# A change to a kernel

A Trainium2 kernel in raw Bass. Each change is traced through the code before it is run; then its result is given, and at the end why.

## The inputs

From the reference program:

~~~python
kernel_name = 'mk_cond_seq_d1_seqx_r2_b22e02'
~~~

The reference program's inputs, by name, type and shape:

~~~text
x: float32 [2, 2048, 576]
cond_1152: float32 [2, 576]
L0_cond_W_qkv: float32 [576, 1728]
L0_cond_b_qkv: float32 [1728]
L0_cond_W_proj: float32 [576, 576]
L0_cond_b_proj: float32 [576]
L0_cond_W_fc1: float32 [576, 2304]
L0_cond_b_fc1: float32 [2304]
L0_cond_W_fc2: float32 [2304, 576]
L0_cond_b_fc2: float32 [576]
L0_cond_W_ada: float32 [576, 3456]
L0_cond_b_ada: float32 [3456]
~~~

## The kernel

This version passes the check below. Parts that the changes do not touch are left out, as marked.

~~~python
from contextlib import ExitStack
import numpy as np
import concourse.bass as bass
from concourse import mybir
F = mybir.dt.float32
R = mybir.dt.float32r
ALU = mybir.AluOpType
ACT = mybir.ActivationFunctionType
AX = mybir.AxisListType
B = 2
L = 2048
C = 576
# ... lines 13 to 43 left out
class Scope:
    def __init__(self, nc, ctx, tag, top, side="left"):
        self.nc, self.ctx, self.tag, self.top, self.side = nc, ctx, tag, top, side
    def sb(self, name, shape, dt=F):
        return self.ctx.enter_context(self.nc.sbuf_tensor(f"{self.tag}_{name}", shape, dt, side=self.side))
    def ps(self, name, shape):
        return self.ctx.enter_context(self.nc.psum_tensor(f"{self.tag}_{name}", shape, F))
# ... lines 51 to 167 left out
        e.activation(self.tf, self.src, ACT.Identity, bias=self.bias)
# ... lines 169 to 252 left out
def program(nc, x, cond, W_qkv, b_qkv, W_proj, b_proj, W_fc1, b_fc1, W_fc2, b_fc2, W_ada, b_ada, out):
# ... lines 254 to 270 left out
    with ExitStack() as top:
        P = Scope(nc, top, "g", top)
        ident = P.sb("ident", [128, 128])
# ... lines 274 to 277 left out
        with ExitStack() as late:
            with ExitStack() as both:
# ... lines 280 to 289 left out
                with ExitStack() as ctx:
                    tile = phase_qkv(nc, Scope(nc, ctx, "a", top), ident, adaT, eps, bq, sc, qs0, ks0, qb0, hh0, lo0,
# ... lines 292 to 303 left out
                with ExitStack() as last:
                    W = Prefetch(Scope(nc, last, "w", top), stg, gt, [w0, w1], ah0, al0)
                    with ExitStack() as ctx:
                        rest = phase_attention(nc, Scope(nc, ctx, "b", top), W, tile, ident, qs0, ks0, qb0, k1, mx,
# ... lines 308 to 310 left out
                    with ExitStack() as ctx:
                        phase_proj(nc, Scope(nc, ctx, "c", top), W, rest, first, N, ident, ks0, adaT, eps, xf, ot, sm, rm,
# ... lines 313 to 316 left out
def phase_qkv(nc, A, ident, adaT, eps, bq, sc, qs0, ks0, qb0, hh0, lo0, mx, gd, xf, cond, W_ada,
# ... lines 318 to 357 left out
    s_cond, s_ident, s_cz = A.sem("cond"), A.sem("ident"), A.sem("cz")
# ... lines 359 to 526 left out
    def tensor(e):
        def prepare(c, n):
# ... lines 529 to 535 left out
            for t in range(4):
                ins = e.transpose(pt[i % 2][:, t * 128:t * 128 + 128], xn[:, t, kt * 128:kt * 128 + 128], ident[:, :])
            ins.then_inc(s_tp, 1)
        def modulation(vi, p):
# ... lines 540 to 552 left out
            elif p == 9 and v in (3, 4):
                e.wait_ge(s_row, 3 * vi + 3)
                for kt in range(KT):
                    ins = e.transpose(sp[0][:, kt * 2:kt * 2 + 2], row[:, kt * 128:kt * 128 + 128], ident[0:2, 0:2])
# ... lines 557 to 569 left out
        def max_rows():
            e.wait_ge(s_nm, 1)
            e.wait_ge(s_mx, 4 * UQ)
            e.transpose(sp[0][0:4, 0:128], nm[:, :], ident[:, :]).then_inc(s_mt, 1)
# ... lines 574 to 584 left out
            ins.then_inc(s_mm, 1)
        def first_products():
            pairs = [passes_t(wh, wl, wm, wr, hh[0], lo[0], slice(2 * C + u % 2 * HALF, 2 * C + (u % 2 + 1) * HALF),
                              slice(u // 2 * 128, u // 2 * 128 + 128)) for u in range(4)]
            for kt in range(KT):
                if kt == 0:
                    idle(8)
                e.wait_ge(s_hh, kt + 1)
                e.wait_ge(s_vhi, kt + 1)
                e.wait_ge(s_vlo, kt + 1)
                if kt == 4:
                    e.wait_ge(s_lo, KT)
                for u in range(4):
                    for k in (3 * kt, 3 * kt + 1):
                        w, a = pairs[u][k]
                        ins = e.matmul(pm[u][:, 0:HALF], w, a, start=k == 0, stop=k == 13)
                    if kt == KT - 1:
                        ins.then_inc(s_mm, 1)
                if kt < 3:
                    prepare(0, 7 + kt)
                if kt < 4:
                    e.wait_ge(s_lo, kt + 1)
                    for u in range(4):
                        w, a = pairs[u][3 * kt + 2]
                        e.matmul(pm[u][:, 0:HALF], w, a, start=False, stop=False)
        def idle(n):
            for _ in range(n):
                e.transpose(sp[1][:, 0:128], ident[:, :], ident[:, :])
        def first_modulation():
            for kt in range(KT):
                if kt == 1:
                    idle(12)
                n = 128 if kt < 4 else 65
                e.wait_ge(s_wq[kt], 16 if kt < 4 else 32)
                for j in (0, 2, 1, 3):
                    r = 64 * (j // 2)
                    ins = e.matmul(pm[j][r:r + 2, 0:HALF], sc[0:n, kt, :], wa0[kt][0:n, j * HALF:(j + 1) * HALF],
                                   start=kt == 0, stop=kt == KT - 1)
            ins.then_inc(s_am0, 1)
        def turn_modulation():
            e.wait_ge(s_row0, 7)
            for kt in range(KT):
                ins = e.transpose(sp[0][:, kt * 66:kt * 66 + 66], row0[:, kt * 128:kt * 128 + 128], ident[0:66, 0:66])
            ins.then_inc(s_am0, 1)
        e.wait_ge(s_ident, 2)
        idle(8)
        e.wait_ge(s_cond, 16)
        for kt in range(KT):
            ins = e.transpose(cT[:, kt, :], row[:, kt * 128:kt * 128 + 128], ident[0:2, 0:2])
        ins.then_inc(s_ct, 1)
        idle(8)
        e.wait_ge(s_sc, 5)
        first_modulation()
        e.wait_ge(s_ident, 3)
        for n in range(7):
            prepare(0, n)
        turn_modulation()
        for c in range(NCH):
            h, l = hh[c % 2], lo[c % 2]
            for k, (kind, n) in enumerate(steps(c)):
                if kind == "qk":
                    vi, p = mod_step(c, n)
                    if vi is not None:
                        modulation(vi, p)
                for m in maxima(c, kind, n):
                    score_max(m)
                if (c, kind, n) == (NCH - 1, "qk", 5):
                    max_rows()
                if (c, kind, n) == (0, "v", 0):
                    first_products()
                elif (c, kind, n) == (0, "v", 1):
                    pass
                elif kind == "qk":
                    product(c, 8 + n, passes(wh, wl, wm, wr, h, l, slice(n * 128, n * 128 + 128), slice(0, CH)),
                            pm[(c * UN + 8 + n) % 4][:, :])
                else:
                    for n2 in range(2):
                        u = 2 * n + n2
                        product(c, u, passes_t(wh, wl, wm, wr, h, l, slice(2 * C + n2 * HALF, 2 * C + (n2 + 1) * HALF),
                                               slice(n * 128, n * 128 + 128)), pm[(c * UN + u) % 4][:, 0:HALF])
# ... lines 665 to 670 stand in the diff
            if n < 2:
                e.wait_ge(s_x[i], 16 * (c // 2 + 1))
                if c:
                    e.wait_ge(s_tp, KT * c)
                for t in range(2 * n, 2 * n + 2):
                    for g in range(2):
                        e.bn_stats(st[:, t, g, :], xin[i][:, t, g * HALF:(g + 1) * HALF]).then_inc(s_bn, 1)
            if n == 1:
                for t in range(4):
                    e.wait_ge(s_bn, 8 * c + 2 * t + 2)
                    e.bn_aggr(mv[:, t, :], st[:, t, :, :]).then_inc(s_st, 1)
                e.wait_ge(s_sd, c + 1)
                e.reciprocal(rs[:, :], sd[:, :]).then_inc(s_rs, 1)
            elif n in (2, 3):
                e.wait_ge(s_rs, c + 1)
                for t in range(2 * n - 4, 2 * n - 2):
                    for a, z, d in ((0, C, 0), (512, C, C)):
                        ins = e.tensor_scalar(xn[:, t, d:d + z - a], xin[i][:, t, a:z], mv[:, t, 0:1], rs[:, t:t + 1],
                                              ALU.subtract, ALU.mult)
                if n == 3:
                    ins.then_inc(s_xn, 1)
            elif 5 <= n < 10:
                kt = n - 5
                k = c * KT + kt
                j = k % 2
                e.wait_ge(s_hf, k + 1)
                if c > 1:
                    e.wait_ge(s_mm, UN * (c - 1))
                if k > 2:
                    e.tensor_copy(hh[i][:, kt, :], hf[j][:, :]).then_inc(s_hh, 1)
                e.wait_ge(s_hh, k + 1)
                if kt < 4:
                    e.tensor_tensor(lo[i][:, kt, :], hf[j][:, :], hh[i][:, kt, :].bitcast(F), ALU.subtract).then_inc(
                        s_lo, 1)
                else:
                    e.tensor_tensor(hh[i][64:128, kt, :], hf[j][64:128, :], hh[i][64:128, kt, :].bitcast(F),
                                    ALU.subtract).then_inc(s_lo, 1)
        def modulation(vi, p):
            v = VS[vi]
            if p == 3:
                e.wait_ge(s_am, vi + 1)
                e.wait_ge(s_bad, 32 * (vi + 1))
                if vi == 1:
                    e.wait_ge(s_gd, 16)
                elif vi > 1:
                    e.wait_ge(s_tr, vi - 1)
                for j in range(2):
                    e.tensor_tensor(row[:, j * HALF:(j + 1) * HALF], sp[j][64 * j:64 * j + 2, 0:HALF],
                                    bad[:, j * HALF:(j + 1) * HALF], ALU.add).then_inc(s_row, 1)
                e.wait_ge(s_row, 3 * vi + 2)
                e.tensor_copy(row[:, C:640], row[:, 512:C]).then_inc(s_row, 1)
            elif p == 9 and v in (3, 4):
                e.wait_ge(s_tr, vi)
                e.tensor_scalar(adaT[:, v, :, :].rearrange("p k b -> p (k b)"), sp[0][:, 0:10],
                                1.0 if v == 4 else 0.0, None, ALU.add).then_inc(s_ad, 1)
        def first_modulation():
            e.wait_ge(s_am0, 1)
            e.wait_ge(s_row0, 1)
            for j in range(2):
                e.tensor_copy(row0[0:2, j * HALF:(j + 1) * HALF], pm[j][0:2, 0:HALF]).then_inc(s_row0, 1)
            e.tensor_copy(row0[0:2, C:640], pm[1][0:2, HALF - 64:HALF]).then_inc(s_row0, 1)
            e.wait_ge(s_am0, 2)
            turned = sp[0][:, 0:66 * KT].rearrange("p (k r) -> p k r", r=66)
            for v in range(2):
                e.tensor_scalar(adaT[:, v, :, :], turned[:, :, 64 * v:64 * v + 2], 1.0 if v else 0.0, None,
                                ALU.add).then_inc(s_row0, 1)
        e.memset(row[:, C:640], 0.0).then_inc(s_cz, 1)
        e.memset(eps[:, :], EPS).then_inc(s_cz, 1)
        e.memset(row0[:, :], 0.0).then_inc(s_row0, 1)
        e.wait_ge(s_sc, 1)
        e.tensor_scalar(e1[:, :, :], ex[:, :, :], 1.0, None, ALU.add).then_inc(s_sc, 1)
        e.wait_ge(s_sc, 2)
        e.reciprocal(rc[:, :, :], e1[:, :, :]).then_inc(s_sc, 1)
        e.wait_ge(s_sc, 3)
        e.wait_ge(s_ct, 1)
        e.tensor_tensor(sc[:, :, :], cT[:, :, :], rc[:, :, :], ALU.mult).then_inc(s_sc, 1)
        e.wait_ge(s_sc, 4)
        e.memset(sc[64:65, 4, :], 1.0).then_inc(s_sc, 1)
        for n in range(5):
            prepare(0, n)
# ... lines 751 to 850 left out
    def gpsimd(e):
        def ones(i):
            e.memset(vx[i][:, :, :, D:D + 1].rearrange("p h t o -> p (h t) o"), 1.0).then_inc(s_on, 1)
        e.memset(ident[:, :], 0.0).then_inc(s_ident, 1)
        e.wait_ge(s_ident, 1)
        e.affine_select(out=ident[:, :], in_=ident[:, :], compare_op=ALU.not_equal, fill=1.0, base=0,
# ... lines 857 to 874 left out
def phase_attention(nc, A, W, tile, ident, qs0, ks0, qb0, k1, mx, gd, md, W_proj, b_proj, xf, qkh, qkl, vd,
# ... lines 876 to 894 left out
    ring = [A.ps(f"st{i}", [128, 512]) for i in range(3)]
    op = A.ps("op", [128, 512])
    ring += [A.ps(f"st{i}", [128, 512]) for i in range(3, 7)]
# ... lines 898 to 909 left out
    for hb in range(NHB + 1):
        s = Step()
        s.hb, s.last = hb, None
        s.b = hb // 2 if hb % 2 == 0 else None
        s.late = plan[-1].last if plan else 1
        s.units, s.scores = [], []
        for kind in ("mx", "st", "st", "mx"):
            if kind == "st" and hb < NHB:
                x = 4 * hb + 2 * len(s.scores)
# ... lines 919 to 926 left out
        s.now = hb - 1 if hb else None
        s.block = (hb - 5) // 4 if hb > 4 and hb % 4 == 1 else None
        s.sums = (hb - 7) // 4 if hb > 6 and hb % 4 == 3 else None
        s.summed = (hb - 11) // 4 if hb > 10 and hb % 4 == 3 else None
        s.inverse = (hb - 12) // 4 if hb > 11 and hb % 4 == 0 else None
        s.inverted = (hb - 14) // 4 if hb > 13 and hb % 4 == 2 else None
        s.divide = (hb - 16) // 4 if hb > 15 and hb % 4 == 0 else None
        s.over = (hb - 17) // 4 if hb > 16 and hb % 4 == 1 else None
        plan.append(s)
    def bank(k):
        return ring[k % 7]
# ... lines 938 to 958 left out
    def sync(e):
# ... lines 960 to 989 left out
        for s in plan:
            i, kt = weight(s.b)
            if i is not None:
                if i == 1 and kt < 2:
                    e.wait_ge(W.w[0].lo, KT)
                W.w[i].load(e, kt, W.stg, W_proj)
            if s.late is not None:
                max_rows(s.late)
            if s.inverse is not None:
                W.inverse_out(e, s.inverse, rm)
            if s.hb < NHB:
                h, r = divmod(s.hb, 16)
                if r == 0 and h + 1 < NH:
                    load(h + 1, rows_a, qa, ka, s_qa)
                if r == 8 and h + 1 < NH:
                    load(h + 1, rows_b, qb, kb, s_qb)
                if r == 4 and h + 1 < NH:
                    load_v(h + 1)
            if s.over is not None:
                W.store(e, s.over, ot)
            if s.block is not None:
                W.sums_out(e, s.block, sm)
            if s.sums is not None:
                W.sums_in(e, s.sums, sm)
            if s.inverted is not None:
                W.inverse_in(e, s.inverted, rm)
            if s.b == LAST - 2:
                for i in range(2):
                    e.wait_ge(s_o[i], 16 * NBLK // 4)
                W.load_tokens(e, 0, W.oi, ot)
            elif s.b == LAST + 1:
                W.load_x(e, 0, W.x1, xf)
        e.wait_ge(s_qa, 128 * (NH - 1))
        e.wait_ge(s_qb, 128 * (NH - 1))
        for i in range(NB):
            e.wait_ge(s_m[i], 64 * (4 * NH // NB - 1 + i))
        for i in range(2):
            e.wait_ge(s_v[i], 16 * NH // 2)
        e.wait_ge(W.s_a[0], 48)
        e.wait_ge(W.s_x[0], 16)
        e.wait_ge(W.s_bc, 64)
        e.wait_ge(W.s_sr, 16 * (NBLK - 1))
        e.wait_ge(W.s_rb, 16 * (NBLK - 3))
        for w in W.w:
            w.loaded(e)
    def tensor(e):
        def score_max(n, *slots):
            h, k = divmod(n, 32)
            q, c, i = k // 2, k % 2, h % NB
            queries, keys = slice(q * 128, q * 128 + 128), slice(c * 512, c * 512 + 512)
            if k == 0:
                loaded(e, h, s_qa)
            for a in range(2):
                r = slice(64 * a, 64 * a + D)
                bank_free(e, slots[a])
                e.matmul(bank(slots[a])[:, :], qa[i][r, queries], ka[i][r, keys], start=True, stop=True).then_inc(s_s, 1)
        def scores_t(x, *slots):
            h, p, j = x // 64, x // 16, x % 16 // 2
            i = h % NB
            if j == 0:
                loaded(e, h, s_qb)
                rows_there(e, p)
            keys, queries = slice(j * 128, j * 128 + 128), slice(p % 4 * 512, p % 4 * 512 + 512)
            for a in range(2):
                r = slice(64 * a, 64 * a + 64)
                bank_free(e, slots[a])
                e.matmul(bank(slots[a])[:, :], ka[i][r, keys], qa[i][r, queries], start=True, stop=False)
            for a in range(2):
                r = slice(64 * a, 64 * a + ROWS)
                e.matmul(bank(slots[a])[:, :], kb[i][r, keys], qb[i][r, queries], start=False, stop=True).then_inc(s_st, 1)
        def products(g):
            h, blk, j = g // 32, g // 8, g % 8
            if g % 32 == 0:
                e.wait_ge(s_v[h % 2], 16 * (h // 2 + 1))
            if g == 0:
                e.wait_ge(tile.s_tf, NCH * NF)
            elif j == 0:
                e.wait_ge(s_oa, 2 * blk)
            e.wait_ge(s_p, 2 * g + 2)
            for a in range(2):
# ... lines 1070 to 1082 stand in the diff
    def vector(e):
        def score_max(n, *slots):
            p, k = n // UQ, n % 32
            if p > 4:
                e.wait_ge(s_nm, p - 3)
            m, c = 2 * (n - THERE), k % 2
            for a in (0, 1) if c else (1, 0):
                src = bank(slots[a])[:, :]
                if c or a:
                    e.wait_ge(s_s, m + a + 1)
                else:
                    e.wait_ge(s_cp, m // 4 + 1)
                    src = early[:, :]
                col = 2 * c + a
                e.tensor_reduce(mx[:, k // 2, col:col + 1], src, AX.X, ALU.max).then_inc(s_mx, 1)
        def row_max(p):
            e.wait_ge(s_nm, p)
            if p > 1:
                e.wait_ge(s_mx, 2 * (UQ * (p + 1) - THERE))
                e.wait_ge(s_mt, p - 1)
            q = p % 4 * 4
            e.tensor_reduce(nm[:, 0:4], mx[:, q:q + 4, :], AX.X, ALU.max, negate=True).then_inc(s_nm, 1)
            e.wait_ge(s_nm, p + 1)
            if p > 1:
                e.wait_ge(s_mh, 2 * p - 2)
            e.transpose(nt[:, :], nm[:, :]).then_inc(s_mt, 1)
            e.wait_ge(s_mt, p)
            rows_there(e, p - 1)
            e.tensor_copy(mh[:, :], nt[:, :]).then_inc(s_mh, 1)
            e.wait_ge(s_mh, 2 * p - 1)
            e.tensor_tensor(ml[:, :], nt[:, :], mh[:, :].bitcast(F), ALU.subtract).then_inc(s_mh, 1)
        e.memset(nm[:, :], 0.0).then_inc(s_nm, 1)
        row_max(1)
        for s in plan:
            if s.block is not None:
                i = s.block % 2
                e.wait_ge(s_pv, 8 * (s.block + 1))
                if s.block > 1:
                    e.wait_ge(s_oc, s.block - 1)
                e.tensor_copy(oa[i][:, :], op[64:64 + VW, :]).then_inc(s_oa, 1)
                e.tensor_copy(ob[i][:, :], op[0:VW, :]).then_inc(s_oa, 1)
            if s.hb == 0:
                tile.low(e)
            for u in s.units:
                score_max(*u)
                if u[0] % UQ == UQ - 1:
                    row_max(u[0] // UQ)
            if s.summed is not None:
                W.invert(e, s.summed)
    def scalar(e):
        def first_out(n, slot, _):
            m = 2 * (n - THERE)
            e.wait_ge(s_s, m + 1)
            if m:
                e.wait_ge(s_mx, m - 2)
            e.activation(early[:, :], bank(slot)[:, :], ACT.Copy).then_inc(s_cp, 1)
        def exps(x, k):
            g, a = divmod(x, 2)
            e.wait_ge(s_st, x + 1)
            if g >= NP and a == 0:
                e.wait_ge(s_pv, g - NP + 1)
            e.activation(pt[g % NP][:, a * 512:a * 512 + 512], bank(k)[:, :], ACT.Exp, scale=SCALE).then_inc(s_p, 1)
        for s in plan:
            if s.hb == 0:
                tile.evict(e)
            for u in s.units[0:1]:
                first_out(*u)
            for x, *slots in s.scores:
                for a in range(2):
                    exps(x + a, slots[a])
            i, kt = weight(before(s, 2))
            if i is not None:
                W.w[i].high(e, kt, W.stg)
            kt = plan[s.hb - 1].ready if s.hb else None
            if kt is not None:
                e.wait_ge(W.s_a[0], 48)
                e.activation(W.ah[:, kt, :], W.oi[:, kt, :], ACT.Copy).then_inc(W.s_ah, 1)
    def gpsimd(e):
        def low(kt):
            e.wait_ge(W.s_ah, kt + 1)
# ... lines 1163 to 1211 left out
def phase_proj(nc, A, W, rest, first, N, ident, ks0, adaT, eps, xf, ot, sm, rm, W_fc1, b_fc1, hth, htl, hw,
# ... lines 1213 to 1249 left out
    def beside(c):
        places = [[] for _ in range(8)]
# ... lines 1252 to 1293 left out
    def ring(c, n):
# ... lines 1295 to 1303 left out
    def sync(e):
# ... lines 1305 to 1317 left out
        for kind, c, n in work():
# ... lines 1319 to 1360 left out
            elif kind == "store":
# ... lines 1362 to 1367 left out
                elif c < SPARE:
                    for kt in (range(3), range(3, KT))[n]:
                        r = 128 if kt < 4 else 64
                        e.wait_ge(s_hf, c * KT + kt + 1)
                        e.dma_start(hw[kt, 0:r, rows], hr[0:r, ring(c, kt), :]).then_inc(s_ho[c % 2], 16)
# ... lines 1373 to 1380 left out
    def tensor(e):
        for kind, c, n in work():
            i, k = c % 2, c * KT + n
            if kind == "back":
                e.wait_ge(s_xn, 4 * (c + 1))
                turned_free(e, kind, k)
                for t in range(4):
                    ins = e.transpose(pt[place[kind, k] % 4][:, t * 128:t * 128 + 128],
                                      xn[:, t, n * 128:n * 128 + 128], ident[:, :])
# ... lines 1390 to 1479 left out
    def scalar(e):
# ... lines 1481 to 1487 left out
        for kind, c, n in work():
# ... lines 1489 to 1513 left out
            elif kind == "back" and c not in (0, SPARE):
                e.wait_ge(s_tb, k + 1)
                ring_free(e, c, n)
                e.activation(hr[:, ring(c, n), :], pt[place[kind, k] % 4][:, :], ACT.Identity,
# ... lines 1518 to 1571 left out
def phase_mlp(nc, A, first, N, gd, hth, htl, hw, y1, y2, of, W_fc1, b_fc1, W_fc2, b_fc2):
# ... lines 1573 to 1626 left out
    def bank(n, f):
        ring = pf + pm if n == 0 else pf[0:1] + pm + pf[1:4]
        return ring[f % 8]
# ... lines 1630 to 1647 left out
    def sync(e):
        def load_w(k):
            src, r0, rows, c0, cols, _, _ = piece(k)
# ... lines 1651 to 1897 left out
~~~

## The check

Each version is built for the chip and then run in the instruction-level simulator with its race detector on. The run must end, and the outputs must be finite and agree with the reference within bounds. A version can fail by a data race, a semaphore race, a deadlock, NaN or inf, wrong values, a read of memory that it has not written, or a refusal by the build. The simulator fills memory that was never written with NaN and refuses most reads of bytes that still belong to an earlier tile.

## Change 1, to the kernel above

~~~diff
--- before.py
+++ after.py
@@ -665,6 +665,7 @@
                 if c + 1 < NCH:
                     for p in step(c, k):
                         prepare(c + 1, p)
+        idle(10)
     def vector(e):
         def prepare(c, n):
             i = c % 2
@@ -1070,13 +1071,20 @@
                 ins = e.matmul(op[64 * a:64 * a + VW, :], vs[h % 2][:, j + 8 * a, :],
                                pt[g % NP][:, a * 512:a * 512 + 512], start=j == 0, stop=j == 7)
             ins.then_inc(s_pv, 1)
+        def idle(n):
+            for _ in range(n):
+                e.transpose(op[:, 0:128], ident[:, :], ident[:, :])
         for s in plan:
             for u in s.units[0:1]:
                 score_max(*u)
             for x in s.scores:
                 scores_t(*x)
+            if s.hb == 0:
+                idle(3)
             for u in s.units[1:2]:
                 score_max(*u)
+            if s.hb == 0:
+                idle(4)
             if s.now is not None:
                 products(2 * s.now)
                 products(2 * s.now + 1)
~~~

### Trace

1. Hunk 1 adds `idle(10)` at the end of the `tensor` queue of `phase_qkv`: ten 128x128 transposes of `ident` into `sp[1][:, 0:128]`, with no wait or increment. Hunk 2a defines an `idle` in `phase_attention` writing `op[:, 0:128]`. Hunk 2b calls `idle(3)` at `s.hb == 0` after the scores. Hunk 2c calls `idle(4)` at `s.hb == 0` after the second maxima unit. No semaphore, tile or shape is added.

2. Operands: `ident` is fp32 [128, 128] from scope `g`, opened on `top`, and is a parameter of `phase_attention`, so the name resolves. It was filled under `s_ident`, which the tensor queue of the first phase waited on. `op` is [128, 512] fp32 in PSUM, and 128 columns are 512 bytes of one 2 KiB bank. The form matches the earlier `idle`, so legality raises no fault.

3. Could the transposes spoil accumulation in `op`? The first `products` matmul uses `start=j == 0`, that is g = 0 at hb = 1. The Trainium skill's PSUM page says a first matmul clears the written bits of its bank and quadrants and overwrites. The idle transposes run only at hb = 0, before every product on the same engine, so no partial sum is open in `op`.

4. Is `op` free at hb = 0? Its first writer used to be `products(0)`, at hb = 1, which contains `if g == 0:` then `e.wait_ge(tile.s_tf, NCH * NF)`. `products` reads `vs` (guarded by `s_v`) and `pt` (guarded by `s_p`), and writes `op`. The `s_tf` wait therefore points at `op`: its bank holds something that the tile's eviction must read first.

5. What does the eviction read? `e.activation(self.tf, self.src, ACT.Identity, bias=self.bias)` reads `self.src`, and the scalar queue calls `tile.evict(e)` at hb = 0, inside the attention phase. Work left over from the earlier phase is thus still unread when this phase begins. The printed allocation places three ring banks, then `op`, then four more, so `op` is fourth of eight.

6. Does the arithmetic agree? There are eight token-feature units, and 2C = 1152 gives nine `qk` units, so UN = 17 is consistent with `8 + n`. If NCH is 4 and the last product is qk n = 8, its index is 3*17 + 16 = 67, and 67 % 4 = 3: `pm[3]`, a fourth bank if `pm` is allocated first. The allocation order in `phase_qkv` and the Tile class constructor are left out; this only supports step 4.

7. Is `idle(3)` ordered after that read? On tensor at hb = 0: `score_max` takes two slots, the two `scores_t` take four, then `idle(3)`. That is six slots of a seven-bank ring, all first uses, so no recycled bank forces a wait on scalar. The remaining calls that could wait are `loaded` for `s_qb`, and `rows_there(e, 0)`. The body of `rows_there` is not printed; vector's chain for row 1 (`s_nm`, `s_mt`, `s_mh`) runs before `tile.low` and takes nothing from scalar. Nothing printed before `idle(3)` waits on `tile.s_tf`.

8. `idle(4)` comes after the second unit, slots 6 and 7. Slot 7 is `ring[0]` again, whose reader is `first_out`, issued after `tile.evict` on scalar. Its `bank_free`, not printed, would probably bring an order after the eviction. So `idle(4)` looks safer than `idle(3)`.

9. Hunk 1: the printed readers of `sp[1]` are vector's `modulation` additions at p == 3. Later products and `max_rows` (waiting for `s_nm` and `s_mx`) follow them on tensor, but the banks of the remaining score maxima are not printed. This place stays undecided. It adds no cyclic wait.

10. Weighing: `idle(3)` writes a bank whose previous guard, `tile.s_tf`, is taken one step later at g = 0, while scalar may still read `src` there. The PSUM page also names a matmul write beside a ScalarE read in one bank and quadrant as a collision, with no arbitration. The forecast is a data race between the idle transposes on `op` and the tile's eviction; the residue of doubt is the unseen bank of `src` and `rows_there`.

Verdict before the run: it fails with a data race (chance of passing: 17 in 100).

### Result

The version failed with a data race.

~~~text
PsumBankConflict: PSUM bank conflict (core 0): Activation READ(a_pm3) and the earlier PE WRITE(b_op) both use PSUM bank 3, partitions 0-31, and nothing orders them: the earlier instruction is PE instruction #2236 and engine Activation is only synchronized with PE instructions through #2223.
Prior Instruction I-7622 :  PE Matmult out=[dt.float32@b_op_set:[[512, 128], [1, 128]]] in=[dt.float32@g_ident_set:[[128, 128], [1, 128]], dt.float32@g_ident_set:[[128, 128], [1, 128]]] start_tensor_calc=True stop_tensor_calc=True is_transpose=True tile_size=(128, 128) tile_position=(0, 0) 
Current Instruction I-28728 : ACT Activation wait:S[a_s_qo0]>=1248 out=[dt.float32@a_tf_set:[[1024, 128], [1, 512]]] in=[dt.float32@a_pm3_set:[[512, 128], [1, 512]], dt.float32@g_bq_set+8:[[9, 128], [1, 1]], 1, 0] func=ActivationFunctionType.Identity 
~~~

## Trying a fix

Step 10 found this fault. PE Matmult I-7622, PE instruction #2236, is a transpose of `idle(3)` into `b_op`. Activation I-28728 is the eviction read of `a_pm3` in the same PSUM bank 3, ordered only with PE through #2223. The repair puts `tile.s_tf` ahead of `idle(3)`.

~~~diff
--- before.py
+++ after.py
@@ -1081,4 +1081,5 @@
                 scores_t(*x)
             if s.hb == 0:
+                e.wait_ge(tile.s_tf, NCH * NF)
                 idle(3)
             for u in s.units[1:2]:
~~~

The count is the one that `products` already takes, so both idle groups now follow the eviction. A deadlock is unlikely: `tile.evict` is scalar's first work, and the next maxima reuse `ring[0]`, which `first_out` reads after the eviction. `idle(10)` on `sp[1]` keeps a small doubt, since the banks of the last maxima are not printed; the message does not name it. Left-out lines could still make `s_tf` depend on later tensor work. Chance of passing: 88 in 100.

The patched version passed the check.

The run confirms that the added wait orders both idle groups after the eviction without a deadlock; it was not run on a chip. The patch cures the fault. It gives up any overlap of `idle(3)` with the eviction, and the second maxima unit now waits for the whole eviction too. That the next maxima reuse `ring[0]` rests on left-out slot lines. `idle(10)` passed only together with the rest, so no run proves it alone.

## Why change 1 failed

The deciding rule is the check's: two engines that use the same partitions of one PSUM bank need an order between them. Before the change, `op` was first written in `products(0)`, one plan step later and behind the `s_tf` wait. A chip is harmed too: the PSUM page of the Trainium skill gives an error and wrong reads for simultaneous access, and a transpose that lands before the read overwrites unread columns 0 to 127.

The trace in hindsight. Step 7 decided it, following step 4's inference from the `s_tf` wait. Step 6 supposed four chunks, where the printed B and L give 4096 tokens and, with 512-token chunks, eight: the index is 7*17 + 16 = 135, and its remainder by 4 is again 3. The message bears out the shared bank. Steps 6, 7 and 8 rested partly on left-out lines: the allocation order, `rows_there` and `bank_free`. Step 8's view of `idle(4)` was not run by itself. Step 9's doubt over `sp[1]` is eased, since the patched version keeps `idle(10)` and passes.

To carry over. When warm-up matmuls or transposes are added at the start of a phase, map their output bank to the earlier phase's tensors, and check that something orders them after the last use of those tensors. Here the wait guarding the bank's first real write does so once it precedes them.
